# Gate logits: high and low halves of the gate weights laid side by side in one moving operand, summed on the Vector engine

A Trainium2 kernel in raw Bass, reviewed for correctness before it was run.

## The reference

~~~python
import numpy as np
import jax
import jax.numpy as jnp
def _softmax(x, axis=-1):
    return jax.nn.softmax(x, axis=axis)
def _gelu(x):
    return jax.nn.gelu(x, approximate=True)
def _silu(x):
    return jax.nn.silu(x)
def _sigmoid(x):
    return jax.nn.sigmoid(x)
def _layernorm(x, axis=-1, eps=1e-05):
    m = jnp.mean(x, axis=axis, keepdims=True)
    v = jnp.var(x, axis=axis, keepdims=True)
    return (x - m) / jnp.sqrt(v + eps)
def _scatter_add(tgt, idx, src, axis=0):
    return tgt.at[idx].add(src)
def _segment_sum(src, seg, n):
    return jax.ops.segment_sum(src, seg, n)
kernel_name = 'mk_audio_tower_d1_tok_audfeat256_r4_fec024'
def setup_inputs(seed: int=0):
    np.random.seed(seed)
    _w = jnp.asarray
    def _rec_inputs():
        import jax
        import jax.numpy as jnp
        _rk = jax.random.key(seed)
        x = -0.000392918 + 0.999932 * jax.random.normal(jax.random.fold_in(_rk, 1), (64, 125, 16), jnp.float32)
        return x
    x = _rec_inputs()
    def _L0_tok_setup():
        import jax, jax.numpy as jnp
        import numpy as np
        PATCH = 16
        STRIDE = 8
        EPS = 1e-05
        key = jax.random.key(seed)
        k1, k2, k3 = jax.random.split(key, 3)
        B, S, F, D = (128, 2048, 16, 64)
        in_dim = F * PATCH
        x = jax.random.normal(k1, (B, S, F), dtype=jnp.float32)
        bound = 1.0 / np.sqrt(in_dim)
        W = jax.random.uniform(k2, (D, in_dim), minval=-bound, maxval=bound, dtype=jnp.float32)
        b = jax.random.uniform(k3, (D,), minval=-bound, maxval=bound, dtype=jnp.float32)
        gamma = jnp.ones((D,), dtype=jnp.float32)
        beta = jnp.zeros((D,), dtype=jnp.float32)
        return {'x': x, 'W': W, 'b': b, 'gamma': gamma, 'beta': beta}
    _L0_tok_all = _L0_tok_setup()
    _L0_tok_in = {k: v for k, v in _L0_tok_all.items() if k in ('W', 'b', 'gamma', 'beta')}
    del _L0_tok_all
    def _L0_attn_setup():
        import jax, jax.numpy as jnp
        import numpy as np
        B, S, F, H = (4, 256, 64, 8)
        SCALE = float(F) ** 0.5
        key = jax.random.key(seed)
        ks = jax.random.split(key, 5)
        return {'q_input': jax.random.normal(ks[0], (B, S, F), dtype=jnp.float32), 'Wq': jax.random.normal(ks[1], (F, F * H), dtype=jnp.float32) * 0.02, 'Wk': jax.random.normal(ks[2], (F, F * H), dtype=jnp.float32) * 0.02, 'Wv': jax.random.normal(ks[3], (F, F * H), dtype=jnp.float32) * 0.02, 'Wo': jax.random.normal(ks[4], (F * H, F), dtype=jnp.float32) * 0.02}
    _L0_attn_all = _L0_attn_setup()
    _L0_attn_in = {k: v for k, v in _L0_attn_all.items() if k in ('Wq', 'Wk', 'Wv', 'Wo')}
    del _L0_attn_all
    def _L0_ffn_setup():
        import jax, jax.numpy as jnp
        import numpy as np
        B, S, H, F, E, K = (8, 1024, 64, 128, 16, 2)
        EPS = 1e-05
        key = jax.random.key(seed)
        ks = jax.random.split(key, 9)
        sc = 0.02
        return {'x': jax.random.normal(ks[0], (B, S, H), dtype=jnp.float32), 'gate_w': jax.random.normal(ks[1], (H, E), dtype=jnp.float32) * sc, 'gate_b': jnp.zeros((E,), dtype=jnp.float32), 'w1': jax.random.normal(ks[2], (E, H, F), dtype=jnp.float32) * sc, 'b1': jnp.zeros((E, F), dtype=jnp.float32), 'w2': jax.random.normal(ks[3], (E, F, H), dtype=jnp.float32) * sc, 'b2': jnp.zeros((E, H), dtype=jnp.float32), 'gamma': jnp.ones((H,), dtype=jnp.float32), 'beta': jnp.zeros((H,), dtype=jnp.float32)}
    _L0_ffn_all = _L0_ffn_setup()
    _L0_ffn_in = {k: v for k, v in _L0_ffn_all.items() if k in ('gate_w', 'gate_b', 'w1', 'b1', 'w2', 'b2', 'gamma', 'beta')}
    del _L0_ffn_all
    return {'x': x, 'L0_tok_W': _L0_tok_in['W'], 'L0_tok_b': _L0_tok_in['b'], 'L0_tok_gamma': _L0_tok_in['gamma'], 'L0_tok_beta': _L0_tok_in['beta'], 'L0_attn_Wq': _L0_attn_in['Wq'], 'L0_attn_Wk': _L0_attn_in['Wk'], 'L0_attn_Wv': _L0_attn_in['Wv'], 'L0_attn_Wo': _L0_attn_in['Wo'], 'L0_ffn_gate_w': _L0_ffn_in['gate_w'], 'L0_ffn_gate_b': _L0_ffn_in['gate_b'], 'L0_ffn_w1': _L0_ffn_in['w1'], 'L0_ffn_b1': _L0_ffn_in['b1'], 'L0_ffn_w2': _L0_ffn_in['w2'], 'L0_ffn_b2': _L0_ffn_in['b2'], 'L0_ffn_gamma': _L0_ffn_in['gamma'], 'L0_ffn_beta': _L0_ffn_in['beta']}
def reference(x, L0_tok_W, L0_tok_b, L0_tok_gamma, L0_tok_beta, L0_attn_Wq, L0_attn_Wk, L0_attn_Wv, L0_attn_Wo, L0_ffn_gate_w, L0_ffn_gate_b, L0_ffn_w1, L0_ffn_b1, L0_ffn_w2, L0_ffn_b2, L0_ffn_gamma, L0_ffn_beta):
    import jax
    import jax.numpy as jnp
    def _L0_tok_ref(x, W, b, gamma, beta):
        import jax, jax.numpy as jnp
        import numpy as np
        PATCH = 16
        STRIDE = 8
        EPS = 1e-05
        B, S, F = x.shape
        starts = jnp.arange(0, S - PATCH + 1, STRIDE)
        idx = starts[:, None] + jnp.arange(PATCH)[None, :]
        patches = x[:, idx, :].reshape(B, idx.shape[0], PATCH * F)
        y = jnp.einsum('bpi,di->bpd', patches, W) + b
        mu = jnp.mean(y, axis=-1, keepdims=True)
        var = jnp.mean(jnp.square(y - mu), axis=-1, keepdims=True)
        return (y - mu) * jax.lax.rsqrt(var + EPS) * gamma + beta
    def _L0_attn_ref(q_input, Wq, Wk, Wv, Wo):
        import jax, jax.numpy as jnp
        import numpy as np
        B, S, F, H = (4, 256, 64, 8)
        SCALE = float(F) ** 0.5
        b, s, f = q_input.shape
        h = Wq.shape[1] // f
        q = (q_input.reshape(b * s, f) @ Wq).reshape(b, s, f, h)
        k = (q_input.reshape(b * s, f) @ Wk).reshape(b, s, f, h)
        v = (q_input.reshape(b * s, f) @ Wv).reshape(b, s, f, h)
        qkt = jnp.einsum('bifh,bjfh->bijh', q, k)
        attn = jax.nn.sigmoid(qkt * SCALE)
        wv = jnp.einsum('bijh,bjfh->bifh', attn, v)
        wv = wv.reshape(b * s, f * h)
        out = jax.nn.relu(wv @ Wo)
        return out.reshape(b, s, f)
    def _L0_ffn_ref(x, gate_w, gate_b, w1, b1, w2, b2, gamma, beta):
        import jax, jax.numpy as jnp
        import numpy as np
        B, S, H, F, E, K = (8, 1024, 64, 128, 16, 2)
        EPS = 1e-05
        gate_logits = x @ gate_w + gate_b
        topk_vals, topk_idx = jax.lax.top_k(gate_logits, K)
        topk_w = jax.nn.softmax(topk_vals, axis=-1)
        h = jax.nn.relu(jnp.einsum('bsh,ehf->bsef', x, w1) + b1)
        expert_out = jnp.einsum('bsef,efh->bseh', h, w2) + b2
        sel = jnp.take_along_axis(expert_out, topk_idx[:, :, :, None], axis=2)
        moe = jnp.sum(topk_w[..., None] * sel, axis=2)
        y = x + moe
        mu = jnp.mean(y, axis=-1, keepdims=True)
        var = jnp.var(y, axis=-1, keepdims=True)
        return (y - mu) / jnp.sqrt(var + EPS) * gamma + beta
    h = _L0_tok_ref(x, L0_tok_W, L0_tok_b, L0_tok_gamma, L0_tok_beta)
    h = h + _L0_attn_ref(_layernorm(h, axis=-1), L0_attn_Wq, L0_attn_Wk, L0_attn_Wv, L0_attn_Wo)
    h = h + _L0_ffn_ref(_layernorm(h, axis=-1), L0_ffn_gate_w, L0_ffn_gate_b, L0_ffn_w1, L0_ffn_b1, L0_ffn_w2, L0_ffn_b2, L0_ffn_gamma, L0_ffn_beta)
    return h
_drawn_inputs = setup_inputs
def setup_inputs(seed=0):
    import zlib
    import numpy as np
    out = dict(_drawn_inputs(seed))
    spreads = {'L0_tok_gamma': (1.0, 0.2),
     'L0_tok_beta': (0.0, 0.1),
     'L0_ffn_gate_b': (0.0, 0.1),
     'L0_ffn_b1': (0.0, 0.8),
     'L0_ffn_b2': (0.0, 0.299),
     'L0_ffn_gamma': (1.0, 0.2),
     'L0_ffn_beta': (0.0, 0.1)}
    factors = {'L0_ffn_w1': 7.414, 'L0_ffn_w2': 5.584}
    for name, (base, spread) in spreads.items():
        noise = np.random.default_rng([zlib.crc32(name.encode()), seed]).standard_normal(out[name].shape)
        drawn = base * np.exp(spread * noise) if base else spread * noise
        out[name] = jnp.asarray(drawn.astype(out[name].dtype))
    for name, factor in factors.items():
        out[name] = (out[name] * factor).astype(out[name].dtype)
    return out
~~~

## The kernel before

This version passed the check below.

Parts that the change does not touch are left out, as marked.

~~~python
from contextlib import ExitStack
import concourse.bass as bass
from concourse import mybir
B, S, FEAT = 64, 125, 16
PATCH, STRIDE = 16, 8
P = (S - PATCH) // STRIDE + 1
D, H, E, F = 64, 8, 16, 128
C = STRIDE * FEAT
Q = P + PATCH // STRIDE - 1
TOK = B * P
T = 112
NT = TOK // T
BT = T // P
HALVES = 2
TH = NT // HALVES
N = TH * T
QUADS = 4
W = T // QUADS
PAD = 32
HP = H // 2
EP = E // 2
EPS = 1e-5
APART = -2.0 ** 100
ROWS = 5 * D + 2 * E + E + EP
def audio_tower(nc, x_in, first_in, rows_in, qk_in, vo_in, w1_in, w2_in, gate_in, sel_in, out):
    F32, F32R = mybir.dt.float32, mybir.dt.float32r
    ALU, ACT, AX = mybir.AluOpType, mybir.ActivationFunctionType, mybir.AxisListType
    ctx = ExitStack()
    with ctx:
        def sb(name, shape, dt=F32):
            return ctx.enter_context(nc.sbuf_tensor(name, shape, dt))
        def sem(name):
            return ctx.enter_context(nc.semaphore(name))
        def f32(ap):
            return ap.bitcast(F32)
        first = sb("first", [128, 2 * D + 128 + D])
        tokwT = first[:, 0:2 * D].rearrange("p (c d) -> p c d", d=D)
        ident = first[:, 2 * D:2 * D + 128]
        tokb = first[0:1, 2 * D + 128:].unsqueeze(1).broadcast_to([1, TH, D])
        rows = sb("rows", [128, ROWS])
        tokg, tokbe, ffng, ffnbe = (rows[0:T, i * D:(i + 1) * D] for i in range(4))
        gateb, ids = rows[0:T, 4 * D:4 * D + E], rows[0:T, 4 * D + E:4 * D + 2 * E]
        idup, b12T = rows[:, 4 * D + 2 * E:5 * D + 2 * E], rows[:, 5 * D + 2 * E:]
        qk_w = sb("qk_w", [128, 2, HP, 128])
        vo_w = sb("vo_w", [128, 2, HP, 128])
        gw_raw = sb("gw_raw", [128, E])
        w1_raw = sb("w1_raw", [128, E, F])
        w2_sb = sb("w2_sb", [128, E, D])
        sel_raw = sb("sel_raw", [2 * E, EP * 128 + 128 + N])
        sel = sb("sel", [2 * E, EP * 128], F32R)
        apart_j, apart_i = sb("apart_j", [2, 128], F32R), sb("apart_i", [2, N], F32R)
        fold = sb("fold", [128, 2, D], F32R)
        a_hi, a_lo = sb("a_hi", [128, HP, 2, D], F32R), sb("a_lo", [128, HP, 2, D], F32R)
        b_hi, b_lo = sb("b_hi", [128, HP, 2, D], F32R), sb("b_lo", [128, HP, 2, D], F32R)
        gw_hi, gw_lo = sb("gw_hi", [128, E], F32R), sb("gw_lo", [128, E], F32R)
        w1_hi, w1_lo = sb("w1_hi", [128, E, F], F32R), sb("w1_lo", [128, E, F], F32R)
        xT = sb("xT", [128, HALVES, 2, N])
        warm = sb("warm", [128, 1])
        idle = sb("idle", [128, 128], mybir.dt.bfloat16)
        ones = sb("ones", [1, T])
        h0 = sb("h0", [T, NT, D])
        xn = sb("xn", [T, NT, D])
        dev = sb("dev", [T, NT, D])
        xn2 = sb("xn2", [T, NT, D])
        h1b = sb("h1b", [T, NT, D])
        res = sb("res", [T, NT, D])
        stack = sb("stack", [T, NT, 2, D], F32R)
        stack2 = sb("stack2", [T, NT, 2, D], F32R)
        stats = sb("stats", [T, 4, NT, 6])
        mv = sb("mv", [T, 4, NT, 2])
        var = sb("var", [T, 4, NT])
        rstd = sb("rstd", [T, 4, NT])
        mhalf = sb("mhalf", [T, NT])
        xs = sb("xs", [128, NT * QUADS, PAD], F32R)
        xff = sb("xff", [128, NT * QUADS, PAD])
        tT = sb("tT", [128, HP, TOK])
        u = sb("u", [128, NT, H * D])
        att = sb("att", [128, HALVES, TH // 2, 4 * HP, W])
        bd = sb("bd", [128, HALVES, TH // 2, 4 * HP, QUADS, W])
        oT = sb("oT", [128, HALVES, TH // 2 * T])
        xs2 = sb("xs2", [128, TOK], F32R)
        lg = sb("lg", [T, HALVES, TH, E])
        one1 = sb("one1", [T, HALVES, TH, E])
        one2 = sb("one2", [T, HALVES, TH, E])
        g = sb("g", [T, HALVES, TH, E])
        top8 = sb("top8", [T, HALVES, TH, 8])
        at8 = sb("at8", [T, HALVES, TH, 8], mybir.dt.uint32)
        gap = sb("gap", [T, HALVES, 3, TH])
        gs = sb("gs", [T, HALVES, TH, 2 * E], F32R)
        gT = sb("gT", [2 * E, TOK], F32R)
# ... lines 91 to 95 left out
        bank = [ctx.enter_context(nc.psum_tensor(f"bank{i}", [128, 512], F32)) for i in range(8)]
# ... lines 97 to 104 left out
        (act_a, act_b, act_w1, act_hi, act_xs, act_t, act_u, act_sig, act_bd, act_oT, act_hi2, act_xs2, act_top,
         act_gT, act_z, act_g, act_sel, act_gw) = (sem(n) for n in (
             "act_a", "act_b", "act_w1", "act_hi", "act_xs", "act_t", "act_u", "act_sig", "act_bd", "act_oT",
             "act_hi2", "act_xs2", "act_top", "act_gT", "act_z", "act_g", "act_sel", "act_gw"))
        (dve_link, dve_ones, dve_zero, dve_y, dve_var, dve_xn, dve_lo, dve_a, pool_b, dve_xff, dve_t, dve_u, dve_bd,
         dve_xn2, dve_lo2, dve_lg, dve_gap, dve_gate, dve_z, dve_part, dve_out, dve_gw, dve_fold,
         dve_h0, dve_xs, dve_fin, dve_dev, dve_acc) = (
             sem(n) for n in (
                 "dve_link", "dve_ones", "dve_zero", "dve_y", "dve_var", "dve_xn", "dve_lo", "dve_a", "pool_b",
                 "dve_xff", "dve_t", "dve_u", "dve_bd", "dve_xn2", "dve_lo2", "dve_lg", "dve_gap",
                 "dve_gate", "dve_z", "dve_part", "dve_out", "dve_gw", "dve_fold", "dve_h0", "dve_xs", "dve_fin",
                 "dve_dev", "dve_acc"))
        pool_idle, pool_pads, pool_bd, pool_half, pool_rstd, pool_w1, pool_acc = (
# ... lines 118 to 125 left out
        PAIRS = [[range(h * TH, h * TH + TH // 2), range(h * TH + TH // 2, (h + 1) * TH)] for h in range(HALVES)]
        NORMS = [(0, PAIRS[0][0]), (0, PAIRS[0][1]), (1, PAIRS[0][0]), (1, PAIRS[0][1]), (0, tiles(1)), (1, tiles(1)),
                 (2, tiles(0)), (2, tiles(1)), (3, tiles(0)), (3, PAIRS[1][0]), (3, PAIRS[1][1])]
        EMBED, EMBED_BANK = [PAIRS[0][0], PAIRS[0][1], tiles(1)], (2, 1, 3)
        FINAL, FINAL_BANK = [tiles(0), PAIRS[1][0], PAIRS[1][1]], (7, 7, 2)
        SUMMED = (EP, EP - 2)
        STEPS = [(h, p) for h in range(HALVES) for p in range(EP)]
        ACT_ODD = (0,) + tuple(range(1, len(STEPS) - 1, 2))
# ... lines 134 to 140 left out
        def _(sp):
            sp.dma_start(first[:, :], first_in).then_inc(ld_first, 16)
            for c in range(2):
                cols = slice(c * N // 2, (c + 1) * N // 2)
# ... lines 145 to 150 left out
            sp.dma_start(w1_raw[:, :, :], w1_in).then_inc(ld_w1, 16)
            sp.dma_start(gw_raw[:, :], gate_in).then_inc(ld_gw, 16)
            sp.dma_start(w2_sb[:, :, :], w2_in).then_inc(ld_w2, 16)
            ov = out.rearrange("b p d -> (b p) d").rearrange("(t p) d -> p t d", p=T)
# ... lines 155 to 159 left out
        def _(pool):
# ... lines 161 to 170 left out
            def w1_low(n):
                for _, c in zip(range(n), w1_chunks):
                    pool.wait_ge(act_w1, c // 2 + 1)
                    r = slice(c * E // 8, (c + 1) * E // 8)
                    nc.gpsimd.tensor_tensor(w1_lo[:, r, :], w1_raw[:, r, :], f32(w1_hi[:, r, :]),
                                            ALU.subtract).then_inc(pool_w1, 1)
            def folded_low(lo, full, hi, ready, signal):
                pool.wait_ge(ready, 1)
                nc.gpsimd.tensor_tensor(lo[:, :, :, :], full[:, 0, :, :].rearrange("p h (r d) -> p h r d", d=D),
                                        f32(hi[:, :, :, :]), ALU.subtract).then_inc(signal, 1)
            for n, ts in NORMS[:4]:
                inverse_root(n, ts)
# ... lines 183 to 188 left out
            for k, (h, p) in enumerate(STEPS):
                if 0 < p < SUMMED[h]:
# ... lines 191 to 193 left out
                    nc.gpsimd.tensor_tensor(acc[:, h, :], acc[:, h, :], part[:, k % 2, :],
                                            ALU.add).then_inc(pool_acc, 1)
                if h == 1 and p == 2:
                    inverse_root(3, tiles(0))
# ... lines 198 to 200 left out
        def _(act):
            act.wait_ge(pool_idle, 1)
            nc.scalar.activation(warm[:, :], idle[:, 0:1], ACT.Sigmoid)
            def folded_high(dst, full, bk, ready, signal):
                act.wait_ge(ready, 1)
                if full is not None:
                    nc.scalar.copy(full[:, 0, :, :], bank[bk][:, :].rearrange("p (h n) -> p h n", n=128))
                nc.scalar.copy(dst[:, :, :, :], bank[bk][:, :]).then_inc(signal, 1)
            def w1_high(c):
                act.wait_ge(ld_w1, 16)
                r = slice(c * E // 4, (c + 1) * E // 4)
                nc.scalar.copy(w1_hi[:, r, :], w1_raw[:, r, :]).then_inc(act_w1, 1)
            def high_part(dst, src, ready, count, signal, ts):
                act.wait_ge(ready, count)
                nc.scalar.copy(dst[:, ts[0]:ts[-1] + 1, 0, :], span(src, ts)).then_inc(signal, 1)
            act.wait_ge(ld_sel, 16)
            nc.scalar.copy(apart_j[:, :], sel_raw[0:2, EP * 128:EP * 128 + 128])
            nc.scalar.copy(apart_i[:, :], sel_raw[0:2, EP * 128 + 128:]).then_inc(act_sel, 1)
            for i, ts in enumerate(PAIRS[0]):
                high_part(stack, xn, dve_xn, i + 1, act_hi, ts)
            folded_high(a_hi, None, 7, pe_a, act_a)
            T_BANK = ((0, 1, 7, 6), (7, 2, 3, 5))
            U_BANK = ((2, 3, 5, 4), (7, 2, 3, 5))
            S_BANK = ((0, 1), (1, 6))
            def move_xs():
                act.wait_ge(pool_pads, 1)
                act.wait_ge(pe_xs, 1)
                nc.scalar.copy(xs[:, 0:TH * QUADS, 0:W],
                               bank[2][:, 0:N].rearrange("p (q w) -> p q w", w=W)).then_inc(act_xs, 1)
            def move_t(h):
                for p in ((0, 1, 2, 3), (0, 2))[h]:
                    act.wait_ge(pe_t, HP * h + p + 1)
                    nc.scalar.copy(tT[:, p, h * N:(h + 1) * N], bank[T_BANK[h][p]][:, 0:N]).then_inc(act_t, 1)
            def move_u(h, i):
                act.wait_ge(pe_u, TH * h + i + 1)
                nc.scalar.copy(u[:, h * TH + i, :], bank[U_BANK[h][i]][:, :]).then_inc(act_u, 1)
            def sigmoids(h):
                for par in range(2):
# ... lines 239 to 242 left out
            def expand(h):
# ... lines 244 to 247 left out
                    act.wait_ge(dve_zero, 1)
                for tp, q in ((0, 0), (0, 1), (1, 0)):
                    r = slice(q * PAD, (q + 1) * PAD)
                    nc.scalar.copy(bd[r, h, tp, :, q, :], att[r, h, tp, :, :]).then_inc(act_bd, 1)
            def move_av(h):
                act.wait_ge(pe_av, h + 1)
                nc.scalar.activation(oT[:, h, :], bank[h][:, 0:TH // 2 * T], ACT.Relu).then_inc(act_oT, 1)
            def move_xs2(h):
                act.wait_ge(pe_xs2, h + 1)
                nc.scalar.copy(xs2[:, h * N:(h + 1) * N], bank[(0, 7)[h]][:, 0:N]).then_inc(act_xs2, 1)
            def gate_weights(h):
                act.wait_ge(dve_gap, h + 1)
                nc.scalar.activation(gap[:, h, 1, :], gap[:, h, 0, :], ACT.Sigmoid, scale=-1.0)
                nc.scalar.activation(gap[:, h, 2, :], gap[:, h, 0, :], ACT.Sigmoid).then_inc(act_top, 1)
            move_xs()
            folded_high(b_hi, vo_w, 5, pe_b, act_b)
            move_t(0)
            move_u(0, 0)
            move_u(0, 1)
            high_part(stack, xn, dve_xn, 3, act_hi, tiles(1))
            move_u(0, 2)
            w1_high(0)
            w1_high(1)
            sigmoids(0)
            expand(0)
            move_t(1)
            move_u(1, 0)
            w1_high(2)
            sigmoids(1)
            expand(1)
            move_av(0)
            move_u(1, 2)
            w1_high(3)
            move_u(1, 3)
            act.wait_ge(ld_gw, 16)
            nc.scalar.copy(gw_hi[:, :], gw_raw[:, :]).then_inc(act_gw, 1)
            nc.scalar.copy(sel[:, :], sel_raw[:, 0:EP * 128]).then_inc(act_sel, 1)
            def move_gT(h):
                act.wait_ge(pe_gT, h + 1)
                nc.scalar.copy(gT[:, h * N:(h + 1) * N], bank[(6, 7)[h]][0:2 * E, 0:N]).then_inc(act_gT, 1)
            def hidden(k):
                h, p = STEPS[k]
                for i in range(2 if k in ACT_ODD else 1):
                    act.wait_ge(pe_z, 2 * k + i + 1)
                    if k >= 2:
                        act.wait_ge(pe_o, k - 1)
                    nc.scalar.activation(h1e[:, k % 2, i, :], bank[2 - 2 * (k % 2) + i][:, 0:N], ACT.Relu,
                                         bias=b12T[:, 2 * p + i:2 * p + i + 1]).then_inc(act_z, 1)
            def move_gates(k):
                act.wait_ge(pe_g, k + 1)
                if k >= 2:
                    act.wait_ge(dve_part, k - 1)
                nc.scalar.copy(gbc[:, k % 2, :], bank[6][:, 0:N]).then_inc(act_g, 1)
            high_part(stack2, xn2, dve_xn2, 1, act_hi2, tiles(0))
            move_av(1)
            move_xs2(0)
            hidden(0)
            gate_weights(0)
            hidden(1)
            hidden(2)
            move_gT(0)
            move_gates(0)
            for k in range(3, len(STEPS)):
                hidden(k)
                if k == 3:
                    move_gates(1)
                move_gates(max(k - 1, 2))
                if k == 3:
                    high_part(stack2, xn2, dve_xn2, 2, act_hi2, tiles(1))
                if k == 4:
                    move_xs2(1)
# ... lines 319 to 328 left out
        def _(dve):
            made = [0]
            def link(ins):
                made[0] += 1
                ins.then_inc(dve_link, 1)
                dve.wait_ge(dve_link, made[0])
            def bcast(row):
                return row.unsqueeze(1).broadcast_to([T, TH, row.shape[-1]])
            def wide(col, n):
                return col.unsqueeze(2).broadcast_to([T, col.shape[-1], n])
            def moments(n, src, ts):
                for t in ts:
                    last = nc.vector.bn_stats(stats[:, n, t, :], src(t))
                link(last)
                for t in ts:
                    last = nc.vector.bn_aggr(mv[:, n, t, :], stats[:, n, t, :])
                link(last)
                at = slice(ts[0], ts[-1] + 1)
                nc.vector.tensor_scalar(var[:, n, at], mv[:, n, at, 1], EPS, None, ALU.add).then_inc(dve_var, 1)
            def centre(n, src, ts):
                return nc.vector.tensor_tensor(span(dev, ts), src, wide(mv[:, n, ts[0]:ts[-1] + 1, 0], D),
                                               ALU.subtract)
            def centre_scaled(n, src, gamma, ts):
                for t in ts:
                    last = nc.vector.scalar_tensor_tensor(out=dev[:, t, :], in0=src(t), scalar=mv[:, n, t, 0:1],
                                                          in1=gamma, op0=ALU.subtract, op1=ALU.mult)
                return last
            def normalise(n, dst, ts):
# ... lines 357 to 359 left out
            def normalise_add(n, dst, addend, ts):
                dve.wait_ge(pool_rstd, NORMS.index((n, ts)) + 1)
                for t in ts:
                    last = nc.vector.scalar_tensor_tensor(out=dst[:, t, :], in0=dev[:, t, :],
                                                          scalar=rstd[:, n, t:t + 1], in1=addend(t),
                                                          op0=ALU.mult, op1=ALU.add)
                return last
            def bank_tile(bk):
# ... lines 368 to 390 left out
            def folded_low(lo, hi, bk, ready, signal):
                dve.wait_ge(ready, 1)
                nc.vector.tensor_tensor(lo[:, :, :, :], bank[bk][:, :], f32(hi[:, :, :, :]),
                                        ALU.subtract).then_inc(signal, 1)
            def low(dst, src, high, ready, count, signal, ts):
                dve.wait_ge(high, count)
                dve.wait_ge(ready, count)
                at = slice(ts[0], ts[-1] + 1)
                nc.vector.tensor_tensor(dst[:, at, 1, :], span(src, ts), f32(dst[:, at, 0, :]),
                                        ALU.subtract).then_inc(signal, 1)
            embed_moments(0)
            embed_centre(0)
# ... lines 403 to 420 left out
            T_BANK = ((0, 1, 7, 6), (7, 2, 3, 5))
            U_BANK = ((2, 3, 5, 4), (7, 2, 3, 5))
# ... lines 423 to 425 left out
                nc.vector.tensor_copy(xs[:, TH * QUADS:2 * TH * QUADS, 0:W],
                                      bank[6][:, 0:N].rearrange("p (q w) -> p q w", w=W)).then_inc(dve_xs, 1)
            def move_xff(h):
                dve.wait_ge(pe_xff, h + 1)
                nc.vector.tensor_copy(xff[:, h * TH * QUADS:(h + 1) * TH * QUADS, :],
                                      bank[4][:, :]).then_inc(dve_xff, 1)
            def move_t(h):
                for p in ((), (1, 3))[h]:
                    dve.wait_ge(pe_t, HP * h + p + 1)
                    nc.vector.tensor_copy(tT[:, p, h * N:(h + 1) * N], bank[T_BANK[h][p]][:, 0:N]).then_inc(dve_t, 1)
            def move_u(h, i):
                dve.wait_ge(pe_u, TH * h + i + 1)
                nc.vector.tensor_copy(u[:, h * TH + i, :], bank[U_BANK[h][i]][:, :]).then_inc(dve_u, 1)
            def expand(h):
                dve.wait_ge(act_sig, 2 * h + 2)
                if h == 0:
                    dve.wait_ge(pool_bd, 1)
                for tp, q in ((0, 2), (0, 3), (1, 1), (1, 2), (1, 3)):
                    r = slice(q * PAD, (q + 1) * PAD)
                    nc.vector.tensor_copy(bd[r, h, tp, :, q, :], att[r, h, tp, :, :]).then_inc(dve_bd, 1)
            def residual_moments(h):
                dve.wait_ge(pe_h1, h + 1)
                if h:
                    link(nc.vector.tensor_tensor(half(h1b, 1), bank_half(7), half(h0, 1), ALU.add))
                moments(2, (lambda t: h1b[:, t, :]) if h else bank_tile(4), tiles(h))
            def residual_centre(h):
                src = half(h1b, 1) if h else bank_half(4)
                last = centre(2, src, tiles(h))
                if h:
                    link(last)
                link(nc.vector.tensor_tensor(half(h1b, h), src, bcast(ffnbe), ALU.add))
            def third_norm(h):
                normalise(2, xn2, tiles(h)).then_inc(dve_xn2, 1)
            def gates(h):
                dve.wait_ge(pe_lg, h + 1)
                nc.vector.tensor_tensor(lg[:, h, :, :], bank[(6, 7)[h]][0:T, 0:TH * E].rearrange(
                    "p (t e) -> p t e", e=E), bcast(gateb), ALU.add).then_inc(dve_lg, 1)
                dve.wait_ge(dve_lg, h + 1)
                for i in range(TH):
                    last = nc.vector.max(top8[:, h, i, :], lg[:, h, i, :])
                link(last)
                nc.vector.tensor_tensor(gap[:, h, 0, :], top8[:, h, :, 1], top8[:, h, :, 0],
                                        ALU.subtract).then_inc(dve_gap, 1)
                for i in range(TH):
                    last = nc.vector.max_index(at8[:, h, i, :], top8[:, h, i, :], lg[:, h, i, :])
                link(last)
            def spread_gates(h):
                nc.vector.tensor_tensor(one1[:, h, :, :], bcast(ids), wide(at8[:, h, :, 0], E), ALU.is_equal)
                link(nc.vector.tensor_tensor(one2[:, h, :, :], bcast(ids), wide(at8[:, h, :, 1], E), ALU.is_equal))
                dve.wait_ge(act_top, h + 1)
                nc.vector.tensor_tensor(one1[:, h, :, :], one1[:, h, :, :], wide(gap[:, h, 1, :], E), ALU.mult)
                link(nc.vector.tensor_tensor(one2[:, h, :, :], one2[:, h, :, :], wide(gap[:, h, 2, :], E), ALU.mult))
                link(nc.vector.tensor_tensor(g[:, h, :, :], one1[:, h, :, :], one2[:, h, :, :], ALU.add))
                link(nc.vector.tensor_copy(gs[:, h, :, 0:E], g[:, h, :, :]))
                nc.vector.tensor_tensor(gs[:, h, :, E:2 * E], g[:, h, :, :], f32(gs[:, h, :, 0:E]),
                                        ALU.subtract).then_inc(dve_gate, 1)
            def gated(k):
                h, p = STEPS[k]
                dve.wait_ge(pe_o, k + 1)
                dve.wait_ge(act_g, k + 1)
                dst = part[:, k % 2, :] if p else acc[:, h, :]
                if p and k > 2:
                    dve.wait_ge(pool_acc, pool_sums(k - 2))
                nc.vector.scalar_tensor_tensor(out=dst, in0=bank[4 + k % 2][:, 0:N],
                                               scalar=b12T[:, E + p:E + p + 1], in1=gbc[:, k % 2, :],
                                               op0=ALU.add, op1=ALU.mult).then_inc(dve_part, 1)
            def hidden(k):
                h, p = STEPS[k]
                dve.wait_ge(pe_z, 2 * k + 2)
                if k >= 2:
                    dve.wait_ge(pe_o, k - 1)
                nc.vector.tensor_scalar(h1e[:, k % 2, 1, :], bank[3 - 2 * (k % 2)][:, 0:N],
                                        b12T[:, 2 * p + 1:2 * p + 2], 0.0, ALU.add, ALU.max).then_inc(dve_z, 1)
            def finish_moments(i):
                dve.wait_ge(pe_fin, i + 1)
                src = bank_tile(FINAL_BANK[i])
                if i == 0:
                    link(nc.vector.tensor_tensor(half(res, 0), bank_half(FINAL_BANK[i]), half(xn2, 0), ALU.add))
                    src = lambda t: res[:, t, :]
                moments(3, src, FINAL[i])
                centre_scaled(3, src, ffng, FINAL[i]).then_inc(dve_fin, 1)
            def finish(i):
                dve.wait_ge(dve_fin, i + 1)
                normalise_add(3, res, lambda t: h1b[:, t, :], FINAL[i]).then_inc(dve_out, 1)
            move_xff(0)
            second_norm(2)
            low(stack, xn, act_hi, dve_xn, 3, dve_lo, EMBED[2])
            move_u(0, 3)
            move_xs()
            expand(0)
            move_t(1)
            move_xff(1)
            move_u(1, 1)
            expand(1)
            residual_moments(0)
            residual_centre(0)
            dve.wait_ge(act_gw, 1)
            nc.vector.tensor_tensor(gw_lo[:, :], gw_raw[:, :], f32(gw_hi[:, :]), ALU.subtract).then_inc(dve_gw, 1)
            third_norm(0)
            low(stack2, xn2, act_hi2, dve_xn2, 1, dve_lo2, tiles(0))
            gates(0)
            spread_gates(0)
            residual_moments(1)
            hidden(2)
            residual_centre(1)
            gated(0)
            third_norm(1)
            gated(1)
            for k in range(3, len(STEPS)):
                if k not in ACT_ODD:
                    hidden(k)
                gated(k - 1)
                if k == 3:
                    low(stack2, xn2, act_hi2, dve_xn2, 2, dve_lo2, tiles(1))
                if k == 5:
                    gates(1)
                if k == 6:
                    spread_gates(1)
                if k == 10:
                    finish_moments(0)
                if k == 12:
                    finish(0)
            dve.wait_ge(pool_acc, pool_sums(len(STEPS) - 1))
            dve.wait_ge(dve_part, len(STEPS) - 1)
            nc.vector.tensor_tensor(acc[:, 1, :], acc[:, 1, :], part[:, 0, :], ALU.add).then_inc(dve_acc, 1)
            gated(len(STEPS) - 1)
            finish_moments(1)
            finish_moments(2)
            finish(1)
            finish(2)
        @block.tensor
        def _(pe):
            mm = nc.tensor.matmul
            def keep_warm(n, bk=5):
                for _ in range(n):
                    mm(bank[bk][:, :], idle[:, :], idle[:, :].unsqueeze(1).broadcast_to([128, 4, 128]),
                       start=True, stop=True)
            pe.wait_ge(pool_idle, 1)
            keep_warm(6)
            pe.wait_ge(ld_first, 16)
            pe.wait_ge(dve_ones, 1)
            def embed(n):
                ts, bk = EMBED[n], bank[EMBED_BANK[n]]
                mm(bk[0:T, ts[0] % TH * D:(ts[-1] % TH + 1) * D], ones[:, :], tokb[:, 0:len(ts), :], start=True, stop=True)
                pe.wait_ge(ld_x[n], 16)
                for t in ts:
                    h, i = t // TH, t % TH
                    for c in range(2):
                        last = mm(bk[0:T, i * D:(i + 1) * D], xT[:, h, c, i * T:(i + 1) * T], tokwT[:, c, :],
                                  start=False, stop=(c == 1), skip_group_check=True)
                last.then_inc(pe_y, 1)
            def fold_weights(w, bk, loaded, signal):
                pe.wait_ge(loaded, 16)
                for p in range(HP):
                    last = mm(bank[bk][:, p * 128:(p + 1) * 128], w[:, 0, p, :], w[:, 1, p, :], start=True, stop=True)
                last.then_inc(signal, 1)
            for n in range(len(EMBED)):
# ... lines 583 to 591 left out
            def rejoin(h):
                mm(bank[4][:, :], fold[:, :, :], xs[:, h * TH * QUADS:(h + 1) * TH * QUADS, :],
                   start=True, stop=True).then_inc(pe_xff, 1)
            def queries(h, p, bk):
                rhs = xs[:, h * TH * QUADS:(h + 1) * TH * QUADS, 0:W]
                mm(bank[bk][:, 0:N], a_hi[:, p, :, :], rhs, start=True, stop=False)
                mm(bank[bk][:, 0:N], a_lo[:, p, :, :], rhs, start=False, stop=True).then_inc(pe_t, 1)
            def values(t, bk):
                lhs = xs[:, t * QUADS:(t + 1) * QUADS, :]
                mm(bank[bk][:, :], lhs, b_hi[:, :, :, :], start=True, stop=False)
                mm(bank[bk][:, :], lhs, b_lo[:, :, :, :], start=False, stop=True).then_inc(pe_u, 1)
            def scores(h, par, bk):
                r = slice(par * D, (par + 1) * D)
                mm(bank[bk][:, 0:N], apart_j[:, :], apart_i[:, :], start=True, stop=True)
                for i, t in enumerate(tiles(h)):
                    for q in range(QUADS):
                        at = t * T + q * W
                        last = mm(bank[bk][q * PAD:(q + 1) * PAD, i * HP * W:(i + 1) * HP * W],
                                  xff[r, t * QUADS + q, :], tT[r, :, at:at + W], start=False, stop=True,
                                  skip_group_check=True, tile_position=(par * D, q * PAD))
                last.then_inc(pe_s, 1)
            def attend(h, tp):
                pe.wait_ge(act_bd, 3 * h + (2, 3)[tp])
                pe.wait_ge(dve_bd, 5 * h + (2, 5)[tp])
                for hd in range(H):
                    for i in range(2):
                        t = 2 * tp + i
                        row = ((hd % 2) * 2 + i) * HP + hd // 2
                        last = mm(bank[h][i * D:(i + 1) * D, tp * T:(tp + 1) * T],
                                  u[:, h * TH + t, hd * D:(hd + 1) * D],
                                  bd[:, h, tp, row, :, :], start=(hd == 0), stop=(hd == H - 1))
                if tp == TH // 2 - 1:
                    last.then_inc(pe_av, 1)
            def tokens_first(h, bk):
                if h == 0:
                    pe.wait_ge(dve_h0, 2)
                    mm(bank[bk][0:T, 0:TH * D], ident[0:T, 0:T], half(h0, h), start=True, stop=True)
                pe.wait_ge(act_oT, h + 1)
                for tp in range(TH // 2):
                    dst, src = bank[bk][0:T, tp * 128:(tp + 1) * 128], oT[:, h, tp * T:(tp + 1) * T]
                    if h == 0:
                        last = mm(dst, src, ident, start=False, stop=True, skip_group_check=True)
                    else:
                        last = nc.tensor.transpose(dst, src, ident)
                last.then_inc(pe_h1, 1)
            def features_first2(h, bk):
                pe.wait_ge(dve_lo2, h + 1)
                for i, t in enumerate(tiles(h)):
                    last = nc.tensor.transpose(bank[bk][:, i * T:(i + 1) * T], f32(stack2[:, t, :, :]),
                                               ident[0:T, 0:T])
                last.then_inc(pe_xs2, 1)
            def gate_logits(h, bk):
                pe.wait_ge(act_xs2, h + 1)
                for i, t in enumerate(tiles(h)):
                    for w, first in ((gw_hi, True), (gw_lo, False)):
                        last = mm(bank[bk][0:T, i * E:(i + 1) * E], xs2[:, t * T:(t + 1) * T], w[:, :],
                                  start=first, stop=not first)
                last.then_inc(pe_lg, 1)
            pe.wait_ge(dve_y, 2)
            features_first(0, 2)
            fold_weights(vo_w, 5, ld_vo, pe_b)
            pe.wait_ge(dve_a, 1)
            pe.wait_ge(act_xs, 1)
            queries(0, 0, 0)
            queries(0, 1, 1)
            queries(0, 2, 7)
            queries(0, 3, 6)
            pe.wait_ge(dve_fold, 1)
            rejoin(0)
            pe.wait_ge(pool_b, 1)
            pe.wait_ge(dve_y, 3)
            for i, bk in ((0, 2), (1, 3), (2, 5)):
                values(i, bk)
            pe.wait_ge(dve_xff, 1)
            values(3, 4)
            pe.wait_ge(act_t, 4)
            pe.wait_ge(act_sel, 1)
            scores(0, 0, 0)
            features_first(1, 6)
            scores(0, 1, 1)
            pe.wait_ge(act_u, 3)
            pe.wait_ge(dve_u, 1)
            pe.wait_ge(dve_xs, 1)
            for p, bk in enumerate((7, 2, 3, 5)):
                queries(1, p, bk)
            rejoin(1)
            attend(0, 0)
            pe.wait_ge(act_t, 5)
            values(TH, 7)
            pe.wait_ge(dve_t, 1)
            values(TH + 1, 2)
            pe.wait_ge(dve_xff, 2)
# ... lines 684 to 697 left out
            tokens_first(1, 7)
            pe.wait_ge(dve_gw, 1)
            gate_logits(0, 6)
            def layer1(k):
# ... lines 702 to 706 left out
                for i in range(2):
                    z = bank[2 - 2 * (k % 2) + i][:, 0:N]
                    rhs = xs2[:, h * N:(h + 1) * N]
                    mm(z, w1_hi[:, 2 * p + i, :], rhs, start=True, stop=False)
                    mm(z, w1_lo[:, 2 * p + i, :], rhs, start=False, stop=True).then_inc(pe_z, 1)
            def spread(k):
                h, p = STEPS[k]
                pe.wait_ge(act_gT, h + 1)
                if k:
                    pe.wait_ge(act_g, k)
                mm(bank[6][:, 0:N], sel[:, p * 128:(p + 1) * 128], gT[:, h * N:(h + 1) * N],
                   start=True, stop=True).then_inc(pe_g, 1)
            def layer2(k):
                h, p = STEPS[k]
# ... lines 721 to 725 left out
                for i in range(2):
                    last = mm(bank[4 + k % 2][i * D:(i + 1) * D, 0:N], w2_sb[:, 2 * p + i, :], h1e[:, k % 2, i, :],
                              start=True, stop=True)
                last.then_inc(pe_o, 1)
            def gates_first(h, bk):
# ... lines 731 to 735 left out
            def collect(h):
# ... lines 737 to 741 left out
                for n in parts if h else ():
                    ts = FINAL[n]
                    mm(bank[FINAL_BANK[n]][0:T, ts[0] % TH * D:(ts[-1] % TH + 1) * D], ident[0:T, 0:T],
                       span(xn2, ts), start=True, stop=True)
                for j, (src, ready, count) in enumerate(sums):
                    pe.wait_ge(ready, count)
                    for n in parts:
                        for t in FINAL[n]:
                            i = t % TH
                            last = mm(bank[FINAL_BANK[n]][0:T, i * D:(i + 1) * D], src[:, i * T:(i + 1) * T], idup,
                                      start=(h == 0), stop=True, skip_group_check=True)
                        if j == len(sums) - 1:
                            last.then_inc(pe_fin, 1)
# ... lines 755 to 786 left out
def kernel(**inputs):
# ... lines 788 to 799 left out
    x_in = patches.reshape(2, HALVES, N, C).transpose(1, 3, 0, 2)
    first = _np.concatenate([v["tok_W"].reshape(D, 2, C).transpose(2, 1, 0).reshape(C, 2 * D),
                             _np.eye(128, dtype=f4), spread_rows(v["tok_b"])], axis=1)
    idup = _np.tile(_np.eye(D, dtype=f4), (2, 1))
# ... lines 804 to 813 left out
    qk_in = _np.stack([_np.tile(by_pair(v["attn_Wq"]), (1, 1, 2)), block_diagonal(by_pair(v["attn_Wk"]))], axis=1)
    vo_in = _np.stack([_np.tile(by_pair(v["attn_Wv"]), (1, 1, 2)), block_diagonal(wo)], axis=1)
    w1_in = _np.tile(v["ffn_w1"].transpose(1, 0, 2), (2, 1, 1))
    w2_in = v["ffn_w2"].transpose(1, 0, 2)
    gate_in = _np.tile(v["ffn_gate_w"], (2, 1))
# ... lines 819 to 824 left out
    sel_in[0:2, EP * 128 + 128:] = _np.where(i // P == clip, 0.0, APART)
    nc = _bacc.Bacc("TRN2", target_bir_lowering=False, num_devices=1)
    arrays, args = {}, []
    for name, a in (("x", x_in), ("first", first), ("rows", rows_in), ("qk", qk_in), ("vo", vo_in), ("w1", w1_in),
# ... lines 829 to 831 left out
        args.append(nc.dram_tensor(f"in_{name}_dram", a.shape, _mybir.dt.from_np(a.dtype), kind="ExternalInput").ap())
    out = nc.dram_tensor("out_dram", (B, P, D), _mybir.dt.float32, kind="ExternalOutput").ap()
# ... lines 834 to 837 left out
~~~

## The change

The gate logits came from two matmuls per token tile, one with the high fp32r part of the gate weights and one accumulating the low part. The change keeps both parts in one tensor `gw[128, 2, E]`, so one matmul per tile streams 32 columns and leaves both products next to each other in PSUM. The Vector engine then adds the high product to the bias and adds the low product to that. This halves the PE's matmuls for the gate at the price of one small extra Vector instruction per half.

~~~diff
--- before.py
+++ after.py
@@ -51,9 +51,9 @@
         apart_j, apart_i = sb("apart_j", [2, 128], F32R), sb("apart_i", [2, N], F32R)
         fold = sb("fold", [128, 2, D], F32R)
         a_hi, a_lo = sb("a_hi", [128, HP, 2, D], F32R), sb("a_lo", [128, HP, 2, D], F32R)
         b_hi, b_lo = sb("b_hi", [128, HP, 2, D], F32R), sb("b_lo", [128, HP, 2, D], F32R)
-        gw_hi, gw_lo = sb("gw_hi", [128, E], F32R), sb("gw_lo", [128, E], F32R)
+        gw = sb("gw", [128, 2, E], F32R)
         w1_hi, w1_lo = sb("w1_hi", [128, E, F], F32R), sb("w1_lo", [128, E, F], F32R)
         xT = sb("xT", [128, HALVES, 2, N])
         warm = sb("warm", [128, 1])
         idle = sb("idle", [128, 128], mybir.dt.bfloat16)
@@ -279,9 +279,9 @@
             move_u(1, 2)
             w1_high(3)
             move_u(1, 3)
             act.wait_ge(ld_gw, 16)
-            nc.scalar.copy(gw_hi[:, :], gw_raw[:, :]).then_inc(act_gw, 1)
+            nc.scalar.copy(gw[:, 0, :], gw_raw[:, :]).then_inc(act_gw, 1)
             nc.scalar.copy(sel[:, :], sel_raw[:, 0:EP * 128]).then_inc(act_sel, 1)
             def move_gT(h):
                 act.wait_ge(pe_gT, h + 1)
                 nc.scalar.copy(gT[:, h * N:(h + 1) * N], bank[(6, 7)[h]][0:2 * E, 0:N]).then_inc(act_gT, 1)
@@ -457,10 +457,12 @@
             def third_norm(h):
                 normalise(2, xn2, tiles(h)).then_inc(dve_xn2, 1)
             def gates(h):
                 dve.wait_ge(pe_lg, h + 1)
-                nc.vector.tensor_tensor(lg[:, h, :, :], bank[(6, 7)[h]][0:T, 0:TH * E].rearrange(
-                    "p (t e) -> p t e", e=E), bcast(gateb), ALU.add).then_inc(dve_lg, 1)
+                both = bank[(6, 7)[h]][0:T, 0:TH * 2 * E].rearrange("p (t w e) -> p t w e", w=2, e=E)
+                link(nc.vector.tensor_tensor(lg[:, h, :, :], both[:, :, 0, :], bcast(gateb), ALU.add))
+                nc.vector.tensor_tensor(lg[:, h, :, :], lg[:, h, :, :], both[:, :, 1, :],
+                                        ALU.add).then_inc(dve_lg, 1)
                 dve.wait_ge(dve_lg, h + 1)
                 for i in range(TH):
                     last = nc.vector.max(top8[:, h, i, :], lg[:, h, i, :])
                 link(last)
@@ -519,9 +521,9 @@
             expand(1)
             residual_moments(0)
             residual_centre(0)
             dve.wait_ge(act_gw, 1)
-            nc.vector.tensor_tensor(gw_lo[:, :], gw_raw[:, :], f32(gw_hi[:, :]), ALU.subtract).then_inc(dve_gw, 1)
+            nc.vector.tensor_tensor(gw[:, 1, :], gw_raw[:, :], f32(gw[:, 0, :]), ALU.subtract).then_inc(dve_gw, 1)
             third_norm(0)
             low(stack2, xn2, act_hi2, dve_xn2, 1, dve_lo2, tiles(0))
             gates(0)
             spread_gates(0)
@@ -642,11 +644,10 @@
                 last.then_inc(pe_xs2, 1)
             def gate_logits(h, bk):
                 pe.wait_ge(act_xs2, h + 1)
                 for i, t in enumerate(tiles(h)):
-                    for w, first in ((gw_hi, True), (gw_lo, False)):
-                        last = mm(bank[bk][0:T, i * E:(i + 1) * E], xs2[:, t * T:(t + 1) * T], w[:, :],
-                                  start=first, stop=not first)
+                    last = mm(bank[bk][0:T, i * 2 * E:(i + 1) * 2 * E], xs2[:, t * T:(t + 1) * T], gw[:, :, :],
+                              start=True, stop=True)
                 last.then_inc(pe_lg, 1)
             pe.wait_ge(dve_y, 2)
             features_first(0, 2)
             fold_weights(vo_w, 5, ld_vo, pe_b)
~~~

## The check

The check is the build for the chip, then a run in the instruction-level simulator with its race detector on. The run must end, and the outputs must be finite and agree with the reference within bounds. The ways it can end:

A. it passes
B. a data race: two accesses to the same memory (SBUF, PSUM or DRAM) that nothing orders, a PSUM bank conflict among them
C. a semaphore race: a wait that different increments can meet, or an increment or clear that is not ordered with a wait and can change what the wait sees
D. deadlock or hang: instructions wait on each other for ever, whether the build finds the cycle, the simulator stops, or the run times out
E. NaN or inf turns up in an output or on the way
F. wrong values: finite, but they differ from the reference by more than the check allows
G. a read of memory that was never written or still holds another tile's data, or an access out of bounds
H. the build refuses the kernel: no space, an operand or instruction that the hardware rules do not allow, or a check of the builder such as low-precision accumulation
I. the chip stops the program with an error

## The review, before the run

Sizes: T = 112, TH = 4, E = 16, N = 448. The change touches `gw`, banks 6 and 7 where they hold logits, `lg`, and the semaphores `act_gw`, `dve_gw`, `pe_lg`, `dve_lg` and `dve_link`.

**PSUM bank reuse (highest risk).** The logits now take 4 × 32 = 128 columns of a 512-column bank, where they took 64.
- In bank 6, half 0, the previous contents are half 1 scores, written over columns 0:448 and read by the ScalarE sigmoids. The old 64 columns already overlapped that data and needed the same ordering, which runs through `act_bd`/`dve_bd` into `attend`.
- In bank 7, half 1, `features_first2` wrote columns 0:448 and `move_xs2(1)` read all of them. `pe.wait_ge(act_xs2, h + 1)` orders that read before the logits. The residual read of bank 7 comes earlier still, and `residual_centre(1)` works from `h1b` in SBUF.
- The next writer of either bank is `gates_first`. Its body is not shown, but it transposes `gs`, which the Vector engine finishes only after `gates` and `spread_gates`. Both PSUM reads are therefore over by then.

**`lg` and same-engine order.** The first add is wrapped in `link(...)`, which increments `dve_link` and waits for it. The second add reads and overwrites `lg` in place, so both its read-after-write and its write-after-write are ordered. It carries `.then_inc(dve_lg, 1)`, and `dve.wait_ge(dve_lg, h + 1)` still stands before `max`. `dve_lg` still rises once per half, now after the last PSUM read, so any other waiter on it sees a state at least as late as before.

**`dve_link` count.** `made[0]` grows with each call and only the Vector engine is seen to increment the semaphore, so one more link per half keeps count and wait equal.

**`gw` writers and reader.** ScalarE writes `gw[:, 0, :]` after `ld_gw` and signals `act_gw`. The Vector engine waits `act_gw`, writes the disjoint `gw[:, 1, :]` and signals `dve_gw`. The PE waits `dve_gw` before `gate_logits(0, 6)`, and the second call follows in program order. This is the chain that ordered `gw_hi` and `gw_lo`, each count being one.

**Matmul shape and dtype.** The output is [112, 32] and the moving operand is [128, 2, 16], 32 elements in order (w, e). A flat output with a multi-dimensional moving operand is already used in `values`. Both operands are F32R and every writer of `gw` writes F32R.

**Accumulation flags.** Each matmul is `start=True, stop=True`. A later start clears the bank's bits but not its data, as the Trainium skill's PSUM page says. No later matmul here accumulates onto these columns, so each tile's 32 columns survive.

**Layout and written bits.** Tile i occupies columns 32i to 32i+31, high part first. The view `"p (t w e) -> p t w e"` with w = 2, e = 16 gives t = 4 and matches. All 128 columns on partitions 0:112 are written before the read, and `pe_lg` sits on the last of four in-order matmuls.

**Vector operand rules.** Each add has one PSUM input and one SBUF input. All operands start at partition 0, and output and inputs are [112, 4, 16]. Integer indexing of a rearranged AP is already done with `tokwT[:, c, :]`.

**Numerics.** The sum is now (hi + bias) + lo in place of (hi + lo) + bias, a change of about one fp32 rounding on logits of a few tenths, roughly 1e-8. A flip of the second and third expert needs a gap that small. Over 896 tokens the smallest gap should be near 1e-5 or larger. `max` and `max_index` read the same final `lg`.

**Space and names.** `gw` takes the 128 bytes per partition that the two old tensors took. No shown line still uses `gw_hi` or `gw_lo`, and no other `gw` is visible.

The place that deserves the least trust is bank 7 in half 1, where the body of `gates_first` is not shown, and that of `collect` only in part. Neither depends on the width of the logits.

Chances: A 94%, B 2%, C 0.5%, D 0.5%, E 0.3%, F 1%, G 0.5%, H 1%, I 0.2%.

Forecast: A

## The result

The version passed the check.

## Which parts matter

Each of these was run through the same check:

- the change without its part at lines 461 to 462 (from `nc.vector.tensor_tensor(lg[:, h, :, :], bank[(6, 7)[h]][0:T, 0:TH * E]`) of the kernel before: gave wrong values ("output 0 (64, 14, 64): relative error 3.482e-01 (under 2e-2 is asked for); farthest at (22, 0, 47): -3.0337092876434326 for 1.8405625820159912")

## Why

The change holds because the writer and the reader of the logits changed layout together, and because the older ordering chains still cover a region that is now twice as wide.

**Layout, the place the extra run decides.** `gate_logits` writes tile i at `i * 2 * E:(i + 1) * 2 * E`, streaming `gw[:, :, :]` in order (w, e). Tile i therefore holds its high products in columns 32i to 32i+15 and its low products in 32i+16 to 32i+31. `gates` reads the same 128 columns as `"p (t w e) -> p t w e"` and adds `both[:, :, 0, :]` and `both[:, :, 1, :]`.

The run that kept the new matmul but left out the new `gates` gave wrong values, with a relative error of 3.482e-01. The old reader takes columns 0:64 as four tiles of 16. It then sees tile 0 high, tile 0 low, tile 1 high and tile 1 low as the logits of tiles 0 to 3.

The farthest element fits this. Row (22, 0) is token 22 × 14 = 308, which is tile 2, row 84. The old reader gives that tile the high logits of tile 1, so the token is routed by another token's gate. All of these columns had been written, so the values stayed finite and only the comparison with the reference caught the error.

**Accumulation.** Every matmul is `start=True, stop=True` and no later matmul adds to a finished tile. A later `start` in the same bank clears written-bits, not data, as the Trainium skill's PSUM page states. The four tiles can therefore share a bank. Adding the low half now falls wholly to the Vector engine.

**The in-place add.** The second `tensor_tensor` reads and overwrites `lg`, which the first one wrote. `link(...)` increments `dve_link` and waits for it between the two. `dve_lg` sits on the second add, so `max` starts after both. Dropping the `link`, or leaving `dve_lg` on the first add, would leave a same-engine dependency with no wait. Neither slip was run.

**`gw`.** ScalarE writes slice 0 and signals `act_gw`. The Vector engine waits for that, writes slice 1 and signals `dve_gw`. The PE waits for `dve_gw` before `gate_logits(0, 6)`. One matmul now reads both slices, and the old wait covers both.

**Bank reuse.** In half 0, `pe.wait_ge(act_xs2, h + 1)` comes after `move_xs2(0)`, which follows `move_av(1)` and `sigmoids(1)` in ScalarE's program. The sigmoid reads of the earlier scores thus precede the logits. In half 1 the same wait follows `move_xs2(1)`, which reads columns 0:448 of bank 7. Both earlier uses were already wider than 128 columns, so widening from 64 to 128 needs no new order.

**Numerics.** The sum changes from (hi + lo) + bias to (hi + bias) + lo, about one fp32 rounding. The check passed, so on these inputs no change of the chosen experts large enough to break the bound occurred.

**Not settled.** The margin between second and third expert was not measured. The other parts of the change were not run separately. The body of `gates_first` is not printed, and that of `collect` only in part; for their later use of banks 6 and 7, order rests on the race detector's clean pass.

## On a chip

The pass does not show how the chip rounds the fp32r halves, and so whether a near tie between experts resolves the same way there; nothing shown settles this. It also does not show whether one 32-column matmul plus an extra Vector add is faster than two 16-column matmuls, since no timing is shown.

## The review in hindsight

The forecast was right. The step that decided it was "Tile i occupies columns 32i to 32i+31, high part first", matched against the `"p (t w e) -> p t w e"` view. The run with the `gates` part left out confirms that this pairing carries the result.

Two steps were looser than they read. For bank 6 the review used `act_bd`/`dve_bd` "into `attend`", though the call for half 1 is not printed; the shorter printed chain is `act_xs2`, raised by `move_xs2(0)` after `move_av(1)` on ScalarE. The estimate that the smallest gap "should be near 1e-5 or larger" was asserted, not derived from the inputs. Neither affected the outcome.

The least trust was placed on the later reuse of bank 7. The agreement between writer and reader on the column layout was a part that could give finite wrong values without any ordering fault.

## What to carry to other kernels

When a matmul's output layout in PSUM changes, check every reader's slice and rearrange with actual column numbers: a reader left on the old layout here read written, finite and wrongly assigned values, and only the comparison with the reference showed it. When an accumulation moves from PSUM to the Vector engine, look for the wait between the two dependent Vector instructions and for the signal on the last one. Where several `start=True` groups share a bank in the same quadrants, check that their columns are disjoint and that none accumulates after another has started there, since a start clears the bits of the whole bank in those quadrants, though not its data.
